# A change to a kernel

A Trainium2 kernel in Tile for eight cores. Each change is traced through the code before it is run; then its result is given, and at the end why.

## The inputs

From the reference program:

~~~python
kernel_name = 'mk_metaformer_d1_conv_nchw256_43d981'
~~~

The reference program's inputs, by name, type and shape, before any split over the cores:

~~~text
x: bfloat16 [4, 256, 64, 64]
L0_conv_w_off0: bfloat16 [27, 256, 3, 3]
L0_conv_b_off0: bfloat16 [27]
L0_conv_w0: bfloat16 [256, 256, 3, 3]
L0_conv_b0: bfloat16 [256]
L0_conv_w_off1: bfloat16 [27, 256, 3, 3]
L0_conv_b_off1: bfloat16 [27]
L0_conv_w1: bfloat16 [256, 256, 3, 3]
L0_conv_b1: bfloat16 [256]
L0_conv_w_off2: bfloat16 [27, 256, 3, 3]
L0_conv_b_off2: bfloat16 [27]
L0_conv_w2: bfloat16 [256, 256, 3, 3]
L0_conv_b2: bfloat16 [256]
L0_ffn_gate_w: bfloat16 [256, 8]
L0_ffn_gate_b: bfloat16 [8]
L0_ffn_W1: bfloat16 [8, 256, 512]
L0_ffn_b1: bfloat16 [8, 512]
L0_ffn_W2: bfloat16 [8, 512, 256]
L0_ffn_b2: bfloat16 [8, 256]
~~~

## The kernel

This version passes the check below.

~~~python
import numpy as np
import ml_dtypes
import concourse.bass as bass
import concourse.tile as tile
from concourse import mybir
from concourse.kernels import custom_comms
from concourse.kernels.custom_comms.mesh import tile_mesh_allgather_device
BF = mybir.dt.bfloat16
F32 = mybir.dt.float32
ACT = mybir.ActivationFunctionType
ALU = mybir.AluOpType
AX = mybir.AxisListType
TOK = 2048
CH = 512
ST = 256
NS = 8
ORDER = (0, 7, 1, 6, 2, 5, 3, 4)
LA = 3
PAIRS = [[0, 1], [2, 3], [4, 5], [6, 7]]
def input_shard_spec():
    return {"x": (("core_a", "core_b"), None, None, None)}
def geom(layer):
    if layer == 0:
        rows, cols, halo, pitch = 12, 10, 4, 66
        ws, step = [8] + [4] * 13 + [6], 4
    else:
        rows, cols, halo, pitch = 8, 16, 2, 64
        ws, step = [14, 13, 12, 13, 14], 12
    blocks, x0 = [], -1
    for i, w in enumerate(ws):
        blocks.append((x0, w, i * step))
        x0 += w
    return rows, cols, halo, pitch, step, blocks
ROW_B, ROW_P, ROW_C, KROWS = 96, 97, 105, 106
P = 4 * 64 + 4
def constants():
    su = np.zeros((KROWS, 2, 3, 128), np.float32)
    sm = np.zeros((KROWS, 3, 96), np.float32)
    b27 = np.zeros((27, 672), np.float32)
    for ch in range(18):
        b27[ch, 2 * 128 + 96 + ch] = 1
        for j in range(3):
            su[32 * j + ch, :, 2, 96 + ch] = 1
    for k in range(9):
        g, a = divmod(k, 3)
        for r in range(32):
            col = 32 * a + r
            ch = 2 * k + 1 if r < 16 else 2 * k
            b27[ch, g * 128 + col] = 1
            for j in range(3):
                su[32 * j + ch, :, g, col] = 1
            for v in range(2):
                su[ROW_P + 4 * v + (a if r < 16 else 3), v, g, col] = 1
            if r < 16:
                su[ROW_C, :, g, col] = -r
                sm[ROW_C, g, col] = 40.0
            else:
                su[ROW_C, :, g, col] = (g - 1) - (r - 16)
                b27[18 + k, 384 + g * 96 + col] = 1
                for j in range(3):
                    sm[32 * j + 18 + k, g, col] = 1
    pos = np.zeros((10, 32, 64), np.float32)
    pos[0] = 1
    pos[9] = 1
    for v in range(2):
        rows, cols, halo, pitch, step, blocks = geom(v)
        start = {}
        for (x0, nx, wx0) in blocks:
            for x in range(x0, x0 + nx):
                start[x] = wx0
        for kx in range(3):
            for x in range(64):
                pos[1 + 4 * v + kx, :, x] = x + kx - 1 - start[x + kx - 1]
        for y in range(32):
            pos[4 + 4 * v, y, :] = y % 4 + halo
    tri = np.zeros((8, 8), np.float32)
    for e in range(8):
        for f in range(e):
            tri[e, f] = 1.0
    parts = [("ident", np.eye(128, dtype=np.float32)), ("su", su.reshape(KROWS, -1)), ("sm", sm.reshape(KROWS, -1)),
             ("b27", b27),
             ("tri", np.broadcast_to(tri.reshape(1, 64), (128, 64)))]
    tot = sum(p.shape[1] for _, p in parts)
    buf = np.zeros((128, tot), np.float32)
    off, o = {}, 0
    for n, p in parts:
        buf[:p.shape[0], o:o + p.shape[1]] = p
        off[n] = (o, o + p.shape[1], p.shape[0])
        o += p.shape[1]
    return buf.astype(ml_dtypes.bfloat16), off, pos.reshape(10, TOK).astype(ml_dtypes.bfloat16)
def kernel(tc, ins, outs):
    nc = tc.nc
    out = outs[0]
    pid = nc.partition_id()
    half = pid % 2
    cbuf, coff, cpos = constants()
    c_all = nc.inline_tensor(cbuf, name="c_all")
    c_pos = nc.inline_tensor(cpos, name="c_pos")
    HB = [geom(i)[2] * 64 for i in range(3)]
    PT = [geom(i)[3] for i in range(3)]
    HALO = [geom(i)[2] for i in range(3)]
    Lx = [nc.dram_tensor(f"lrow{i}", [(32 + 2 * HALO[i]) * PT[i], 256], BF) for i in range(3)]
    EE = [None] + [nc.dram_tensor(f"edge{i}", [6 * HB[i], 256], BF) for i in (1, 2)]
    SND = [None] + [nc.dram_tensor(f"send{i}", [2 * HB[i], 256], BF) for i in (1, 2)]
    Hd = [nc.dram_tensor(f"hat{j}", [32, 9 * P], BF) for j in range(4)]
    cw_d = [nc.dram_tensor(f"cwd{c}", [8, CH], BF) for c in range(4)]
    from contextlib import ExitStack
    with tc.sbuf_pool(name="const", bufs=1) as cp, tc.sbuf_pool(name="keep", bufs=1) as kp, \
            tc.psum_pool(name="ps", bufs=1) as pp:
        def pst(shape, dt, tag, bufs):
            return pp.tile(shape, dt, name=tag, tag=tag, bufs=bufs)
        call = cp.tile([128, cbuf.shape[1]], BF, name="call")
        nc.sync.dma_start(out=call[:], in_=c_all[:, :])
        x_c = kp.tile([128, 2, TOK], BF, name="x_c")
        xv = ins["x"].rearrange("b (cc p) h w -> p cc (b h w)", p=128)
        xh = kp.tile([128, 2, 256], BF, name="xh")
        nc.sync.dma_start(out=xh[:], in_=xv[:, :, bass.ds(32 * 64 - half * 256, 256)])
        for o in (0, 3, 1, 2):
            nc.sync.dma_start(out=x_c[:, :, o * CH:(o + 1) * CH], in_=xv[:, :, bass.ds(half * TOK + o * CH, CH)])
        def cst(n):
            a, b, r = coff[n]
            return call[0:r, a:b]
        ident = call[:, coff["ident"][0]:coff["ident"][1]]
        tri = cst("tri")
        gp = kp
        wp_ = kp
        vstack = ExitStack()
        vp = vstack.enter_context(tc.sbuf_pool(name="conv", bufs=1))
        hi = vp.tile([KROWS, TOK], BF, name="hi")
        nc.sync.dma_start(out=hi[96:106, :], in_=c_pos[:, :])
        mhalf = cp.tile([128, 4], F32, name="mhalf")
        nc.vector.memset(mhalf[:], -0.5)
        zer = cp.tile([128, 585], BF, name="zer")
        nc.vector.memset(zer[:], 0.0)
        amax = cp.tile([114, 3, ST], BF, name="amax")
        nc.vector.memset(amax[96:114], 0.0)
        hrow = HALO[0] * PT[0]
        nc.gpsimd.dma_start(out=Lx[0][bass.ds(half * (36 * PT[0]), 128), :], in_=zer[:, 0:256])
        nc.gpsimd.dma_start(out=Lx[0][bass.ds(half * (36 * PT[0]) + 128, 128), :], in_=zer[:, 0:256])
        nc.gpsimd.dma_start(out=Lx[0][bass.ds(half * (36 * PT[0]) + 256, 8), :], in_=zer[0:8, 0:256])
        l0 = Lx[0][:, :]
        nc.gpsimd.dma_start(out=bass.AP(l0.tensor, l0.offset + 64 * 256, [[66 * 256, 40], [1, 512]]), in_=zer[0:40, 0:512])
        for j in range(4):
            nc.gpsimd.dma_start(out=Hd[j][:, :].rearrange("r (q f) -> (r q) f", q=4), in_=zer[:])
        def late_zeros():
            for i in (1, 2):
                for b0 in (0, 5):
                    nc.gpsimd.dma_start(out=EE[i][b0 * HB[i]:(b0 + 1) * HB[i], :], in_=zer[:, 0:256])
        WT, WO, SU, SM, BB = {}, {}, {}, {}, {}
        def load_off_weights(i):
            woraw = vp.tile([27, 2304], BF, name="woraw", tag="woraw")
            nc.sync.dma_start(out=woraw[:], in_=ins[f"L0_conv_w_off{i}"].rearrange("o c a b -> o (c a b)"))
            bo = vp.tile([27, 1], BF, name="bo", tag="bo", bufs=2)
            nc.sync.dma_start(out=bo[:], in_=ins[f"L0_conv_b_off{i}"].rearrange("(o u) -> o u", u=1))
            bb = vp.tile([128, 2], F32, name="bb", tag="bb", bufs=2)
            nc.gpsimd.dma_start(out=bb[:], in_=ins[f"L0_conv_b{i}"].rearrange("(oc p) -> p oc", p=128))
            wo = vp.tile([128, 2, 9, 32], BF, name="wo", tag="wo", bufs=2)
            nc.vector.memset(wo[:], 0.0)
            wv = woraw[:].rearrange("o (c k) -> o k c", k=9)
            for cc in range(2):
                ps = pst([128, 9, 32], BF, "tp", 2)
                for k in range(9):
                    nc.tensor.transpose(ps[:, k, 0:27], wv[:, k, cc * 128:(cc + 1) * 128], ident[0:27, 0:27])
                nc.vector.tensor_copy(wo[:, cc, :, 0:27], ps[:, :, 0:27])
            v = 0 if i == 0 else 1
            su = vp.tile([KROWS, 3 * 128], BF, name="su", tag="su", bufs=2)
            sm = vp.tile([KROWS, 3 * 96], BF, name="sm", tag="sm", bufs=2)
            nc.vector.tensor_copy(su[:], cst("su")[:, v * 384:(v + 1) * 384])
            nc.vector.tensor_copy(sm[:], cst("sm"))
            for dst, a, n in ((su, 0, 384), (sm, 384, 288)):
                pb = pst([1, 384], F32, "tp", 2)
                nc.tensor.matmul(pb[:, 0:n], bo[:], cst("b27")[:, a:a + n], start=True, stop=True)
                nc.vector.tensor_copy(dst[96:97, :], pb[:, 0:n])
            WO[i], SU[i], SM[i], BB[i] = wo, su, sm, bb
        WRAW = {}
        def fetch_conv_weights(i):
            WRAW[i] = wp_.tile([128, 2, 2304], BF, name="wraw", tag="wraw")
            nc.sync.dma_start(out=WRAW[i][:], in_=ins[f"L0_conv_w{i}"].rearrange("(oc p) c a b -> p oc (c a b)", p=128))
        def load_conv_weights(i):
            wraw = WRAW[i]
            wt = wp_.tile([128, 2, 9, 256], BF, name="wt", tag="wt", bufs=2)
            WT[i] = wt
            for cc in range(2):
                for k0 in range(0, 9, 3):
                    ps = pst([128, 3, 256], BF, "tp", 2)
                    for k in range(3):
                        for oc in range(2):
                            wv = wraw[:, oc, :].rearrange("o (c k) -> o k c", k=9)
                            nc.tensor.transpose(ps[:, k, oc * 128:(oc + 1) * 128], wv[:, k0 + k, cc * 128:(cc + 1) * 128], ident)
                    nc.any.tensor_copy(wt[:, cc, k0:k0 + 3, :], ps[:])
                    yield
        def ln_tok(pool, src, ntile, eps, tokbuf):
            mv = pool.tile([128, ntile, 2], F32, name="ln_mv", tag="ln_mv", bufs=3)
            rs = pool.tile([128, ntile], F32, name="ln_rs", tag="ln_rs", bufs=3)
            nm = pool.tile([128, ntile], F32, name="ln_nm", tag="ln_nm", bufs=3)
            ps = pst([128, ntile, 256], BF, "tp", 2)
            for t in range(ntile):
                for cc in range(2):
                    nc.tensor.transpose(ps[:, t, cc * 128:(cc + 1) * 128], src(cc, t), ident)
            for t in range(ntile):
                st = pool.tile([128, 6], F32, name="ln_st", tag="ln_st", bufs=3)
                nc.vector.bn_stats(st[:], ps[:, t, :])
                nc.vector.bn_aggr(mv[:, t, :], st[:])
            nc.gpsimd.tensor_scalar(rs[:], mv[:, :, 1], eps, None, ALU.add)
            nc.gpsimd.tensor_tensor(rs[:], rs[:], mhalf[:, 0:ntile], ALU.pow)
            nc.gpsimd.tensor_tensor(nm[:], mv[:, :, 0], rs[:], ALU.mult)
            nc.gpsimd.tensor_scalar(nm[:], nm[:], -1.0, None, ALU.mult)
            for t in range(ntile):
                nc.scalar.activation(tokbuf[:, t, :], ps[:, t, :], ACT.Identity, bias=nm[:, t:t + 1], scale=rs[:, t:t + 1])
        FC = {}
        FC[0] = wp_.tile([128, 2, 34, 64], BF, name="fc", tag="fc", bufs=2)
        tokh = vp.tile([128, 2, 256], BF, name="tokh")
        ln_tok(vp, lambda cc, t: xh[:, cc, t * 128:(t + 1) * 128], 2, 1e-6, tokh)
        def put_rows(i, row, n, tile_, eng):
            for t in range(n):
                dst = Lx[i][:, :]
                eng.dma_start(out=bass.AP(dst.tensor, dst.offset + (row + 2 * t) * PT[i] * 256, [[PT[i] * 256, 2], [256, 64], [1, 256]]), in_=tile_[:, t, :])
        for t in range(2):
            for q in range(2):
                nc.sync.dma_start(out=Lx[0][bass.ds((1 - half) * (36 * 66) + (2 * t + q) * 66, 64), :], in_=tokh[64 * q:64 * q + 64, t, :])
        def norm_strip(s_):
            tok = vp.tile([128, 2, 256], BF, name="tok", tag="tok", bufs=3)
            ln_tok(vp, lambda cc, t: x_c[:, cc, s_ * ST + t * 128:s_ * ST + (t + 1) * 128], 2, 1e-6, tok)
            put_rows(0, 4 + 4 * s_, 2, tok, nc.sync)
            ps = pst([128, 2, 256], BF, "tp", 2)
            for t in range(2):
                for cc in range(2):
                    nc.tensor.transpose(ps[:, cc, t * 128:(t + 1) * 128], tok[:, t, cc * 128:(cc + 1) * 128], ident)
            nc.any.tensor_copy(FC[0][:, :, 1 + 4 * s_:5 + 4 * s_, :], ps[:].rearrange("p cc (y x) -> p cc y x", x=64))
        def edges(i):
            hb = HB[i]
            hal = vp.tile([128, 256], BF, name="hal", tag="hal")
            if i == 0:
                nc.sync.dma_start(out=hal[0:64, :], in_=Lx[0][3 * 66:3 * 66 + 64, :])
                nc.sync.dma_start(out=hal[64:128, :], in_=Lx[0][36 * 66:36 * 66 + 64, :])
            else:
                nc.sync.dma_start(out=hal[0:64, :], in_=EE[i][bass.ds(half * (2 * hb) + hb - 64, 64), :])
                nc.sync.dma_start(out=hal[64:128, :], in_=EE[i][bass.ds(half * (2 * hb) + 3 * hb, 64), :])
                nc.sync.dma_start(out=Lx[i][0:hb, :], in_=EE[i][bass.ds(half * (2 * hb), hb), :])
                nc.sync.dma_start(out=Lx[i][hb + TOK:2 * hb + TOK, :], in_=EE[i][bass.ds(half * (2 * hb) + 3 * hb, hb), :])
            ps = pst([128, 2, 128], BF, "tp", 2)
            for cc in range(2):
                nc.tensor.transpose(ps[:, cc, :], hal[:, cc * 128:(cc + 1) * 128], ident)
            nc.vector.tensor_copy(FC[i][:, :, 0, :], ps[:, :, 0:64])
            nc.vector.tensor_copy(FC[i][:, :, 33, :], ps[:, :, 64:128])
        SS, WN, SAMP = {}, {}, {}
        cnt = [0]
        def stage_a(i, s_):
            rows, cols, halo, pitch, step, blocks = geom(i)
            nb, wp = len(blocks), rows * cols
            fc, wo = FC[i], WO[i]
            sl = slice(s_ * ST, (s_ + 1) * ST)
            pso = pst([128, ST], F32, "b", 2)
            for kx in (1, 0, 2):
                dx = kx - 1
                xa, xb = max(0, -dx), 64 - max(0, dx)
                for cc in range(2):
                    for ky in range(3):
                        pv = pso[32 * ky:32 * ky + 32, :].rearrange("p (y x) -> p y x", x=64)
                        nc.tensor.matmul(pv[:, :, xa:xb], wo[:, cc, 3 * ky + kx, :],
                                         fc[:, cc, 4 * s_ + ky:4 * s_ + ky + 4, xa + dx:xb + dx],
                                         start=(kx == 1 and cc == 0), stop=(kx == 2 and cc == 1), skip_group_check=True)
            nc.scalar.copy(hi[0:96, sl], pso[0:96, :])
            H = vp.tile([96, 3, ST], BF, name="H", tag="H", bufs=3)
            hs_ = hi[:, sl]
            pu = pst([128, 2, ST], F32, "b", 2)
            p2 = pst([128, 2, ST], F32, "b", 2)
            for g in range(3):
                m = 96 if g < 2 else 114
                nc.tensor.matmul(pu[0:96, g, :] if g < 2 else p2[0:114, 0, :], SU[i][:, g * 128:g * 128 + m], hs_, start=True, stop=True)
            pm = pst([128, 2, ST], F32, "b", 2)
            for g in range(3):
                nc.tensor.matmul(pm[0:96, g, :] if g < 2 else p2[0:96, 1, :], SM[i][:, g * 96:(g + 1) * 96], hs_, start=True, stop=True)
            a = vp.tile([114, 3, ST], BF, name="ha", tag="ha", bufs=2)
            m = vp.tile([96, 3, ST], BF, name="hm", tag="hm", bufs=2)
            nc.scalar.activation(a[0:96, 0:2, :], pu[0:96], ACT.Abs)
            nc.scalar.activation(a[0:114, 2, :], p2[0:114, 0, :], ACT.Abs)
            nc.scalar.activation(m[:, 2, :], p2[0:96, 1, :], ACT.Sigmoid)
            nc.scalar.activation(m[:, 0:2, :], pm[0:96], ACT.Sigmoid)
            nc.vector.tensor_scalar(H[:], a[0:96], 1.0, 0.0, ALU.subtract, ALU.min)
            nc.vector.tensor_tensor(H[:], H[:], m[:], ALU.mult)
            hd = Hd[cnt[0] % 4][:, :]
            cnt[0] += 1
            F = 9 * P
            def hap(off, ap):
                return bass.AP(hd.tensor, hd.offset + off, ap)
            for g in range(3):
                nc.sync.dma_start(out=hap(3 * g * P, [[P + 1, 3], [F, 32], [1, ST]]), in_=H[:, g, :])
            nc.vector.tensor_tensor(amax[96:114, i, :], amax[96:114, i, :], a[96:114, 2, :], ALU.max)
            Ex = vp.tile([128, F], BF, name="Ex", tag="Ex", bufs=2)
            nc.sync.dma_start(out=Ex[0:wp, :], in_=hap(0, [[0, rows], [F, cols], [1, F]]))
            S = vp.tile([128, F], BF, name="S", tag="S", bufs=5)
            nc.sync.dma_start(out=S[0:wp, :], in_=hap(16 * F, [[F, rows], [0, cols], [1, F]]))
            nc.vector.tensor_tensor(S[0:wp], Ex[0:wp], S[0:wp], ALU.mult)
            SS[i, s_] = S
            w = vp.tile([128, nb, 256], BF, name="win", tag="win", bufs=3)
            src = Lx[i][:, :]
            base = src.offset + 4 * s_ * pitch * 256
            if nb < rows:
                for bi in range(nb):
                    nc.gpsimd.dma_start(out=w[0:wp, bi, :],
                                        in_=bass.AP(src.tensor, base + step * bi * 256, [[pitch * 256, rows], [256, cols], [1, 256]]))
            else:
                for r in range(rows):
                    nc.gpsimd.dma_start(out=w[cols * r:cols * (r + 1), :, :],
                                        in_=bass.AP(src.tensor, base + r * pitch * 256, [[256, cols], [256 * step, nb], [1, 256]]))
            WN[i, s_] = w
        def stage_s(i, s_):
            rows, cols, halo, pitch, step, blocks = geom(i)
            wp = rows * cols
            samp = vp.tile([128, 2, 9, 264], BF, name="samp", tag="samp", bufs=2)
            SAMP[i, s_] = samp
            w, S = WN[i, s_], SS[i, s_]
            groups = []
            for bi, b in enumerate(blocks):
                if not groups or sum(x[1] for _, x in groups[-1]) + b[1] > 14:
                    groups.append([])
                groups[-1].append((bi, b))
            Sv = S[0:wp].rearrange("p (k t) -> p k t", k=9)
            for gr in groups:
                xs, nt = gr[0][1][0], sum(x[1] for _, x in gr)
                for cc in range(2):
                    ps = pst([128, CH], F32, "s", 3)
                    pv = ps[:, 0:36 * nt].rearrange("p (k y x) -> p k y x", y=4, x=nt)
                    for bi, (x0, nx, wx0) in gr:
                        rhs = Sv[:, :, x0 + 1:x0 + 2]
                        rhs = bass.AP(rhs.tensor, rhs.offset, [list(rhs.ap[0]), [P, 9], [64, 4], [1, nx]])
                        nc.tensor.matmul(pv[:, :, :, x0 - xs:x0 - xs + nx], w[0:wp, bi, cc * 128:(cc + 1) * 128], rhs, start=True, stop=True)
                    dst = samp[:, cc, :, :].rearrange("p k (y x) -> p k y x", x=66)[:, :, :, xs + 1:xs + 1 + nt]
                    if cc == 0:
                        nc.scalar.copy(dst, pv)
                    else:
                        nc.vector.tensor_copy(dst, pv)
                    yield
        def stage_c(i, s_):
            samp, wt, bb = SAMP[i, s_], WT[i], BB[i]
            sl = slice(s_ * ST, (s_ + 1) * ST)
            if i < 2 and s_ == ORDER[0]:
                FC[i + 1] = wp_.tile([128, 2, 34, 64], BF, name="fc", tag="fc", bufs=2)
            ps = pst([128, 2, ST], F32, "c", 1)
            for oc in range(2):
                n = 0
                for k in range(9):
                    for cc in range(2):
                        nc.tensor.matmul(ps[:, oc, :], wt[:, cc, k, oc * 128:(oc + 1) * 128], samp[:, cc, k, :].rearrange("p (y x) -> p y x", x=66)[:, :, k % 3:k % 3 + 64], start=(n == 0), stop=(n == 17))
                        n += 1
                        yield
            for oc in range(2):
                if i < 2:
                    nc.scalar.activation(FC[i + 1][:, oc, 1 + 4 * s_:5 + 4 * s_, :], ps[:, oc, :].rearrange("p (y x) -> p y x", x=64), ACT.Relu, bias=bb[:, oc:oc + 1])
                else:
                    rl = vp.tile([128, ST], BF, name="rl", tag="rl", bufs=2)
                    nc.scalar.activation(rl[:], ps[:, oc, :], ACT.Relu, bias=bb[:, oc:oc + 1])
                    nc.gpsimd.tensor_tensor(x_c[:, oc, sl], rl[:], x_c[:, oc, sl], ALU.add)
            if i == 2:
                return
            tok = vp.tile([128, 2, 256], BF, name="tok", tag="tok", bufs=3)
            ps = pst([128, 2, 256], BF, "tp", 2)
            for t in range(2):
                y = 1 + 4 * s_ + 2 * t
                for cc in range(2):
                    nc.tensor.transpose(ps[:, t, cc * 128:(cc + 1) * 128], FC[i + 1][:, cc, y:y + 2, :].rearrange("p y x -> p (y x)"), ident)
            nc.any.tensor_copy(tok[:], ps[:])
            if s_ == 0:
                nc.gpsimd.dma_start(out=SND[i + 1][0:128, :], in_=tok[:, 0, :])
            if s_ == 7:
                nc.gpsimd.dma_start(out=SND[i + 1][128:256, :], in_=tok[:, 1, :])
                custom_comms.collective(tc, "AllGather", ALU.bypass, PAIRS, ins=[SND[i + 1][:, :]],
                                        outs=[EE[i + 1][HB[i + 1]:5 * HB[i + 1], :]])
            nc.gpsimd.dma_start(out=Lx[i + 1][HB[i + 1] + s_ * ST:HB[i + 1] + (s_ + 1) * ST, :].rearrange("(t p) c -> p t c", p=128), in_=tok[:])
        def weave(a, b, nb_):
            for _ in a:
                for _ in range(nb_):
                    next(b, None)
            for _ in b:
                pass
        gw = gp.tile([128, 2, 8], BF, name="gw")
        gb = gp.tile([1, 8], BF, name="gb")
        ones1 = gp.tile([1, 128], BF, name="ones1")
        b1 = gp.tile([128, 8, 4], F32, name="b1")
        b1r = gp.tile([32, 128], BF, name="b1r")
        b2 = gp.tile([8, 256], BF, name="b2")
        def gate_consts():
            nc.sync.dma_start(out=gw[:], in_=ins["L0_ffn_gate_w"].rearrange("(dc p) e -> p dc e", p=128))
            nc.sync.dma_start(out=gb[:], in_=ins["L0_ffn_gate_b"].rearrange("(u e) -> u e", u=1))
            nc.vector.memset(ones1[:], 1.0)
            nc.sync.dma_start(out=b1r[:], in_=ins["L0_ffn_b1"].rearrange("e (hc p) -> (e hc) p", p=128))
            psb = pst([128, 32], BF, "tp", 2)
            nc.tensor.transpose(psb[:], b1r[:], ident[0:32, 0:32])
            nc.vector.tensor_copy(b1[:].rearrange("p e h -> p (e h)"), psb[:])
            nc.sync.dma_start(out=b2[:], in_=ins["L0_ffn_b2"][:, :])
        W1, W2 = {}, {}
        def put_expert(e, flat):
            W1[e] = flat[:, 0:1024].rearrange("p (dc h) -> p dc h", dc=2)
            W2[e] = flat[:, 1024:2048].rearrange("p (hc d) -> p hc d", hc=4)
            nc.sync.dma_start(out=W1[e], in_=ins["L0_ffn_W1"][e, :, :].rearrange("(dc p) h -> p dc h", p=128))
            nc.sync.dma_start(out=W2[e], in_=ins["L0_ffn_W2"][e, :, :].rearrange("(hc p) d -> p hc d", p=128))
        XN, CWT, CWB = {}, {}, {}
        def base(c, t):
            return (c if t < 2 else 7 - c) * ST + (t % 2) * 128
        def gate(c):
            tok = gp.tile([128, 4, 256], BF, name="ftok", tag="ftok", bufs=2)
            ln_tok(gp, lambda cc, t: x_c[:, cc, base(c, t):base(c, t) + 128], 4, 1e-5, tok)
            xn = gp.tile([128, 2, CH], BF, name="xn", tag="xn", bufs=4)
            for q in range(2):
                ps = pst([128, 2, 256], BF, "tp", 2)
                for t in range(2):
                    for cc in range(2):
                        nc.tensor.transpose(ps[:, cc, t * 128:(t + 1) * 128], tok[:, 2 * q + t, cc * 128:(cc + 1) * 128], ident)
                nc.any.tensor_copy(xn[:, :, q * 256:(q + 1) * 256], ps[:])
            psl = pst([128, 4, 8], F32, "tp", 2)
            for t in range(4):
                for cc in range(2):
                    nc.tensor.matmul(psl[:, t, :], xn[:, cc, t * 128:(t + 1) * 128], gw[:, cc, :], start=(cc == 0), stop=False)
                nc.tensor.matmul(psl[:, t, :], ones1[:], gb[:], start=False, stop=True)
            lg = gp.tile([128, 4, 8], F32, name="lg", tag="lg", bufs=2)
            nc.vector.tensor_copy(lg[:], psl[:])
            mx = gp.tile([128, 4], F32, name="mx", tag="mx", bufs=2)
            nc.vector.reduce_max(mx[:], lg[:], axis=AX.X)
            ex = gp.tile([128, 4, 8], F32, name="exl", tag="exl", bufs=2)
            nc.vector.tensor_tensor(ex[:], lg[:], mx[:].unsqueeze(2).to_broadcast((128, 4, 8)), ALU.subtract)
            nc.scalar.activation(ex[:], ex[:], ACT.Exp)
            sm_ = gp.tile([128, 4], F32, name="sme", tag="sme", bufs=2)
            nc.vector.reduce_sum(sm_[:], ex[:], axis=AX.X)
            nc.vector.reciprocal(sm_[:], sm_[:])
            nc.vector.tensor_tensor(ex[:], ex[:], sm_[:].unsqueeze(2).to_broadcast((128, 4, 8)), ALU.mult)
            gt = gp.tile([128, 4, 8, 8], F32, name="gt", tag="gt", bufs=2)
            eq = gp.tile([128, 4, 8, 8], F32, name="eq", tag="eq", bufs=2)
            B4 = (128, 4, 8, 8)
            pf = ex[:].unsqueeze(2).to_broadcast(B4)
            pe = ex[:].unsqueeze(3).to_broadcast(B4)
            nc.vector.tensor_tensor(gt[:], pf, pe, ALU.is_gt)
            nc.vector.tensor_tensor(eq[:], pf, pe, ALU.is_equal)
            nc.vector.tensor_tensor(eq[:], eq[:], tri.rearrange("p (e f) -> p e f", f=8).unsqueeze(1).to_broadcast(B4), ALU.mult)
            nc.vector.tensor_add(gt[:], gt[:], eq[:])
            rk = gp.tile([128, 4, 8], F32, name="rk", tag="rk", bufs=2)
            nc.vector.reduce_sum(rk[:], gt[:], axis=AX.X)
            nc.vector.tensor_scalar(rk[:], rk[:], 1.5, None, ALU.is_lt)
            cw = gp.tile([128, 4, 8], BF, name="cw", tag="cw", bufs=2)
            nc.vector.tensor_tensor(cw[:], ex[:], rk[:], ALU.mult)
            cwT = gp.tile([8, CH], BF, name="cwT", tag="cwT", bufs=4)
            ps = pst([8, 512], BF, "tp", 2)
            for t in range(4):
                nc.tensor.transpose(ps[:, t * 128:(t + 1) * 128], cw[:, t, :], ident)
            nc.vector.tensor_copy(cwT[:], ps[:])
            nc.sync.dma_start(out=cw_d[c][:, :], in_=cwT[:])
            XN[c], CWT[c] = xn, cwT
        items = [(i, s_) for i in range(3) for s_ in ORDER]
        load_off_weights(0)
        norm_strip(0)
        norm_strip(1)
        edges(0)
        stage_a(0, 0)
        norm_strip(7)
        norm_strip(6)
        stage_a(0, 7)
        fetch_conv_weights(0)
        norm_strip(2)
        stage_a(0, 1)
        for _ in load_conv_weights(0):
            pass
        for s_ in (5, 3, 4):
            norm_strip(s_)
        late_zeros()
        prep = iter(())
        for n in range(len(items) + 1):
            sgen = stage_s(*items[n]) if n < len(items) else iter(())
            cgen = stage_c(*items[n - 1]) if n > 0 else iter(())
            weave(sgen, cgen, 3)
            if n + LA < len(items):
                if (n + LA) % 8 == 0:
                    edges((n + LA) // 8)
                stage_a(*items[n + LA])
            if n in (0, 8):
                fetch_conv_weights(n // 8 + 1)
            if n in (1, 9):
                load_off_weights(n // 8 + 1)
            if n in (2, 10):
                prep = load_conv_weights(n // 8 + 1)
            next(prep, None)
            next(prep, None)
            if n == 14:
                w01 = wp_.tile([128, 2, 2304], BF, name="wraw", tag="wraw")
                put_expert(0, w01[:, 0, :])
                put_expert(1, w01[:, 1, :])
                gate_consts()
            if n == 17:
                w23 = wp_.tile([128, 2, 9, 256], BF, name="wt", tag="wt", bufs=2)
                w45 = wp_.tile([128, 2, 34, 64], BF, name="fc", tag="fc", bufs=2)
                for q in range(2):
                    put_expert(2 + q, w23[:, q, :, :].rearrange("p a b -> p (a b)"))
                    put_expert(4 + q, w45[:, q, :, :].rearrange("p a b -> p (a b)"))
                w67 = wp_.tile([128, 2, 2048], BF, name="w67")
                for q in range(2):
                    put_expert(6 + q, w67[:, q, :])
            if n >= 18 and n % 2 == 0:
                gate((n - 18) // 2)
        vstack.close()
        with tc.sbuf_pool(name="ffn", bufs=1, reuse_waits="tile") as fp:
            def spread(c):
                cwb = fp.tile([128, 8, CH], BF, name="cwb", tag="cwb", bufs=2)
                src = cw_d[c][:, :]
                nc.sync.dma_start(out=cwb[:], in_=bass.AP(src.tensor, src.offset, [[0, 128], [1, 8 * CH]]))
                CWB[c] = cwb
            def experts(c):
                xn, cwT, cwb = XN[c], CWT[c], CWB[c]
                acc = [pst([128, CH], F32, "b", 2) for _ in range(2)]
                for dc in range(2):
                    nc.tensor.matmul(acc[dc][:], b2[:, dc * 128:(dc + 1) * 128], cwT[:], start=True, stop=False)
                for e in range(8):
                    hs = fp.tile([128, 4, CH], BF, name="hs", tag="hs", bufs=3)
                    for hc in range(4):
                        ps = pst([128, CH], F32, "s", 3)
                        for dc in range(2):
                            nc.tensor.matmul(ps[:], W1[e][:, dc, hc * 128:(hc + 1) * 128], xn[:, dc, :], start=(dc == 0), stop=(dc == 1))
                        nc.scalar.activation(hs[:, hc, :], ps[:], ACT.Gelu, bias=b1[:, e, hc:hc + 1])
                        nc.vector.tensor_tensor(hs[:, hc, :], hs[:, hc, :], cwb[:, e, :], ALU.mult)
                    for dc in range(2):
                        for hc in range(4):
                            nc.tensor.matmul(acc[dc][:], W2[e][:, hc, dc * 128:(dc + 1) * 128], hs[:, hc, :],
                                             start=False, stop=(e == 7 and hc == 3))
                ot = fp.tile([128, 2 * CH], BF, name="ot", tag="ot", bufs=2)
                for dc in range(2):
                    for j, s_ in enumerate((c, 7 - c)):
                        nc.vector.tensor_add(ot[:, dc * CH + j * ST:dc * CH + (j + 1) * ST], x_c[:, dc, s_ * ST:(s_ + 1) * ST],
                                             acc[dc][:, j * ST:(j + 1) * ST])
                every = fp.tile([128, 8, 2 * CH], BF, name="every", tag="every", bufs=2)
                tile_mesh_allgather_device(tc, every[:], ot[:], "R p f -> S p R f", replica_groups=[list(range(8))])
                for b in range(4):
                    for hf in range(2):
                        for j, s_ in enumerate((c, 7 - c)):
                            y0 = 32 * hf + 4 * s_
                            nc.sync.dma_start(out=out[b, :, y0:y0 + 4, :].rearrange("(dc p) h w -> p dc (h w)", p=128),
                                              in_=every[:, 2 * b + hf, :].rearrange("p (dc t) -> p dc t", dc=2)[:, :, j * ST:(j + 1) * ST])
            for c in range(2):
                spread(c)
            for c in range(4):
                if c >= 2:
                    spread(c)
                experts(c)
~~~

## The check

Each version is built for the chip and then run in the instruction-level simulator with its race detector on. The run must end, and the outputs must be finite and agree with the reference within bounds. A version can fail by a data race, a semaphore race, a deadlock, NaN or inf, wrong values, a read of memory that it has not written, or a refusal by the build. The simulator fills memory that was never written with NaN and refuses most reads of bytes that still belong to an earlier tile. Tile gives a tile its slot at its first write; tiles of one tag take their slots in the order in which the code first writes them, while other ready work may be reordered; a deadlock over slots is found when the kernel is built. The race detector takes semaphore waits and drains, with what follows from them, as order. Queue order serves between TensorE's matmuls and transposes, except in the row-tile case below; on another engine it does not order a compute instruction's write after an earlier compute instruction's read, whatever the distance. It also counts as data races, when nothing orders them, two engines on one PSUM bank and 32-partition quadrant, reads included; two matmuls from different row tiles of one tiling mode into one bank and quadrant; and two Pool instructions in which different Q7 cores both read or both write the same 16 partitions, the cores being counted from each operand's start partition. A wait on an engine's compute instruction covers its earlier compute instructions. Most reads of SBUF or PSUM bytes last written under another tensor's name are refused, padding included.

## Change 1, to the kernel above

~~~diff
--- before.py
+++ after.py
@@ -96,6 +96,10 @@
     cbuf, coff, cpos = constants()
     c_all = nc.inline_tensor(cbuf, name="c_all")
     c_pos = nc.inline_tensor(cpos, name="c_pos")
+    sides = np.zeros((256, 2), np.float32)
+    sides[0:128, 1] = 1
+    sides[128:256, 0] = 1
+    c_side = nc.inline_tensor(sides, name="c_side")
     HB = [geom(i)[2] * 64 for i in range(3)]
     PT = [geom(i)[3] for i in range(3)]
     HALO = [geom(i)[2] for i in range(3)]
@@ -115,6 +119,8 @@
         xv = ins["x"].rearrange("b (cc p) h w -> p cc (b h w)", p=128)
         xh = kp.tile([128, 2, 256], BF, name="xh")
         nc.sync.dma_start(out=xh[:], in_=xv[:, :, bass.ds(32 * 64 - half * 256, 256)])
+        side = cp.tile([128, 2], F32, name="side")
+        nc.sync.dma_start(out=side[:], in_=c_side[bass.ds(half * 128, 128), :])
         for o in (0, 3, 1, 2):
             nc.sync.dma_start(out=x_c[:, :, o * CH:(o + 1) * CH], in_=xv[:, :, bass.ds(half * TOK + o * CH, CH)])
         def cst(n):
@@ -135,13 +141,10 @@
         amax = cp.tile([114, 3, ST], BF, name="amax")
         nc.vector.memset(amax[96:114], 0.0)
         hrow = HALO[0] * PT[0]
-        nc.gpsimd.dma_start(out=Lx[0][bass.ds(half * (36 * PT[0]), 128), :], in_=zer[:, 0:256])
-        nc.gpsimd.dma_start(out=Lx[0][bass.ds(half * (36 * PT[0]) + 128, 128), :], in_=zer[:, 0:256])
-        nc.gpsimd.dma_start(out=Lx[0][bass.ds(half * (36 * PT[0]) + 256, 8), :], in_=zer[0:8, 0:256])
         l0 = Lx[0][:, :]
-        nc.gpsimd.dma_start(out=bass.AP(l0.tensor, l0.offset + 64 * 256, [[66 * 256, 40], [1, 512]]), in_=zer[0:40, 0:512])
+        nc.scalar.dma_start(out=bass.AP(l0.tensor, l0.offset + 64 * 256, [[66 * 256, 40], [1, 512]]), in_=zer[0:40, 0:512])
         for j in range(4):
-            nc.gpsimd.dma_start(out=Hd[j][:, :].rearrange("r (q f) -> (r q) f", q=4), in_=zer[:])
+            nc.scalar.dma_start(out=Hd[j][:, :].rearrange("r (q f) -> (r q) f", q=4), in_=zer[:])
         def late_zeros():
             for i in (1, 2):
                 for b0 in (0, 5):
@@ -215,13 +218,16 @@
             for t in range(n):
                 dst = Lx[i][:, :]
                 eng.dma_start(out=bass.AP(dst.tensor, dst.offset + (row + 2 * t) * PT[i] * 256, [[PT[i] * 256, 2], [256, 64], [1, 256]]), in_=tile_[:, t, :])
-        for t in range(2):
-            for q in range(2):
-                nc.sync.dma_start(out=Lx[0][bass.ds((1 - half) * (36 * 66) + (2 * t + q) * 66, 64), :], in_=tokh[64 * q:64 * q + 64, t, :])
+        tokT = vp.tile([128, 2, 256], BF, name="tokT")
+        tokB = vp.tile([128, 2, 256], BF, name="tokB")
+        nc.vector.tensor_scalar(tokT[:], tokh[:], side[:, 0:1], None, ALU.mult)
+        nc.vector.tensor_scalar(tokB[:], tokh[:], side[:, 1:2], None, ALU.mult)
+        put_rows(0, 0, 2, tokT, nc.scalar)
+        put_rows(0, 36, 2, tokB, nc.scalar)
         def norm_strip(s_):
             tok = vp.tile([128, 2, 256], BF, name="tok", tag="tok", bufs=3)
             ln_tok(vp, lambda cc, t: x_c[:, cc, s_ * ST + t * 128:s_ * ST + (t + 1) * 128], 2, 1e-6, tok)
-            put_rows(0, 4 + 4 * s_, 2, tok, nc.sync)
+            put_rows(0, 4 + 4 * s_, 2, tok, nc.scalar)
             ps = pst([128, 2, 256], BF, "tp", 2)
             for t in range(2):
                 for cc in range(2):
@@ -229,18 +235,19 @@
             nc.any.tensor_copy(FC[0][:, :, 1 + 4 * s_:5 + 4 * s_, :], ps[:].rearrange("p cc (y x) -> p cc y x", x=64))
         def edges(i):
             hb = HB[i]
-            hal = vp.tile([128, 256], BF, name="hal", tag="hal")
+            ps = pst([128, 2, 128], BF, "tp", 2)
             if i == 0:
-                nc.sync.dma_start(out=hal[0:64, :], in_=Lx[0][3 * 66:3 * 66 + 64, :])
-                nc.sync.dma_start(out=hal[64:128, :], in_=Lx[0][36 * 66:36 * 66 + 64, :])
+                for cc in range(2):
+                    nc.tensor.transpose(ps[:, cc, 0:64], tokT[64:128, 1, cc * 128:(cc + 1) * 128], ident[64:128, 64:128])
+                    nc.tensor.transpose(ps[:, cc, 64:128], tokB[0:64, 0, cc * 128:(cc + 1) * 128], ident[0:64, 0:64])
             else:
+                hal = vp.tile([128, 256], BF, name="hal", tag="hal")
                 nc.sync.dma_start(out=hal[0:64, :], in_=EE[i][bass.ds(half * (2 * hb) + hb - 64, 64), :])
                 nc.sync.dma_start(out=hal[64:128, :], in_=EE[i][bass.ds(half * (2 * hb) + 3 * hb, 64), :])
                 nc.sync.dma_start(out=Lx[i][0:hb, :], in_=EE[i][bass.ds(half * (2 * hb), hb), :])
                 nc.sync.dma_start(out=Lx[i][hb + TOK:2 * hb + TOK, :], in_=EE[i][bass.ds(half * (2 * hb) + 3 * hb, hb), :])
-            ps = pst([128, 2, 128], BF, "tp", 2)
-            for cc in range(2):
-                nc.tensor.transpose(ps[:, cc, :], hal[:, cc * 128:(cc + 1) * 128], ident)
+                for cc in range(2):
+                    nc.tensor.transpose(ps[:, cc, :], hal[:, cc * 128:(cc + 1) * 128], ident)
             nc.vector.tensor_copy(FC[i][:, :, 0, :], ps[:, :, 0:64])
             nc.vector.tensor_copy(FC[i][:, :, 33, :], ps[:, :, 64:128])
         SS, WN, SAMP = {}, {}, {}
@@ -446,20 +453,23 @@
             nc.sync.dma_start(out=cw_d[c][:, :], in_=cwT[:])
             XN[c], CWT[c] = xn, cwT
         items = [(i, s_) for i in range(3) for s_ in ORDER]
+        order = ExitStack()
+        order.enter_context(tc.manual_schedule(engines={mybir.EngineType.SP, mybir.EngineType.Pool}))
         load_off_weights(0)
         norm_strip(0)
         norm_strip(1)
         edges(0)
-        stage_a(0, 0)
+        fetch_conv_weights(0)
         norm_strip(7)
         norm_strip(6)
+        stage_a(0, 0)
+        norm_strip(2)
         stage_a(0, 7)
-        fetch_conv_weights(0)
-        norm_strip(2)
+        norm_strip(5)
         stage_a(0, 1)
         for _ in load_conv_weights(0):
             pass
-        for s_ in (5, 3, 4):
+        for s_ in (3, 4):
             norm_strip(s_)
         late_zeros()
         prep = iter(())
@@ -479,22 +489,25 @@
                 prep = load_conv_weights(n // 8 + 1)
             next(prep, None)
             next(prep, None)
-            if n == 14:
-                w01 = wp_.tile([128, 2, 2304], BF, name="wraw", tag="wraw")
-                put_expert(0, w01[:, 0, :])
-                put_expert(1, w01[:, 1, :])
+            if n == 13:
                 gate_consts()
-            if n == 17:
-                w23 = wp_.tile([128, 2, 9, 256], BF, name="wt", tag="wt", bufs=2)
-                w45 = wp_.tile([128, 2, 34, 64], BF, name="fc", tag="fc", bufs=2)
-                for q in range(2):
-                    put_expert(2 + q, w23[:, q, :, :].rearrange("p a b -> p (a b)"))
-                    put_expert(4 + q, w45[:, q, :, :].rearrange("p a b -> p (a b)"))
-                w67 = wp_.tile([128, 2, 2048], BF, name="w67")
-                for q in range(2):
-                    put_expert(6 + q, w67[:, q, :])
+            if n in (14, 15):
+                if n == 14:
+                    w01 = wp_.tile([128, 2, 2304], BF, name="wraw", tag="wraw")
+                put_expert(n - 14, w01[:, n - 14, :])
+            if n in (17, 18):
+                if n == 17:
+                    w23 = wp_.tile([128, 2, 9, 256], BF, name="wt", tag="wt", bufs=2)
+                    w45 = wp_.tile([128, 2, 34, 64], BF, name="fc", tag="fc", bufs=2)
+                    w67 = wp_.tile([128, 2, 2048], BF, name="w67")
+                put_expert(n - 15, w23[:, n - 17, :, :].rearrange("p a b -> p (a b)"))
+            if n in (19, 20):
+                put_expert(n - 15, w45[:, n - 19, :, :].rearrange("p a b -> p (a b)"))
+            if n in (21, 22):
+                put_expert(n - 15, w67[:, n - 21, :])
             if n >= 18 and n % 2 == 0:
                 gate((n - 18) // 2)
+        order.close()
         vstack.close()
         with tc.sbuf_pool(name="ffn", bufs=1, reuse_waits="tile") as fp:
             def spread(c):
~~~

### Trace

1. Hunks in the diff's order.
 - `c_side`: a [256, 2] fp32 inline DRAM constant.
 - `side`: a [128, 2] fp32 SBUF tile, loaded on SP from rows `half*128`.
 - Three Pool DMAs that zeroed 264 rows of `Lx[0]` are removed. The pad-column zeroing and the four `Hd` zeroings move to the ACT queue.
 - `tokT`, `tokB`: two masked copies of `tokh`, stored by `put_rows(0, 0, ...)` and `put_rows(0, 36, ...)` on ACT. The four dynamic stores go.
 - `norm_strip` stores on ACT.
 - `edges(0)` transposes `tokT`/`tokB` directly into a "tp" PSUM tile. `hal` stays for i = 1, 2.
 - `manual_schedule` for SP and Pool; the prologue is reordered.
 - Expert loads are spread over n = 14, 15 and 17 to 22; `gate_consts` moves to n = 13.

2. Are the masks the right way round? `sides[0:128, 1] = 1` and `sides[128:256, 0] = 1`. For half = 0, `side[:,0]` = 0 and `side[:,1]` = 1, so `tokT` = 0 and `tokB` = `tokh`. `xh` starts at 2048 - 0, image rows 32..35, which is the bottom halo. For half = 1, `xh` starts at 1792, rows 28..31, the top halo; `tokT` = `tokh` and `tokB` = 0. The old code stored at row `(1-half)*36`, the same places. Correct.

3. Is every byte of `Lx[0]` still written? It has 40 rows of pitch 66. `put_rows(0, 0, 2, ...)` writes rows 0..3, columns 0..63; `put_rows(0, 36, 2, ...)` rows 36..39; the eight strips rows 4..35. Columns 64 and 65 come from the DMA with step 66*256, 40 rows and 512 elements. Its last element ends at (64 + 39*66 + 2)*256 = 2640*256, the exact end of the tensor. The writes are disjoint, and the window of strip 7 reads rows 28..39 only. The removed zeroing leaves no hole.

4. Are the multiplies legal? `nc.vector.tensor_scalar(tokT[:], tokh[:], side[:, 0:1], None, ALU.mult)` has one SBUF tensor input and an fp32 [128,1] scalar, both starting at partition 0. The Trainium skill's VectorE page allows a [P,1] scalar at its own dtype. `tokh` is fully written by `ln_tok`, and `side` by its load. Legal.

5. `edges(0)`, addresses. `tokT[64:128, 1, ...]` holds halo row 3 (t = 1, second 64 tokens), the row just above the shard. `tokB[0:64, 0, ...]` holds halo row 0 below it. They go to `ps[:, cc, 0:64]` and `ps[:, cc, 64:128]`, then to FC rows 0 and 33. The old code fetched `Lx[0]` rows 3 and 36, so the values match. Identities `ident[64:128, 64:128]` and `ident[0:64, 0:64]` are true 64×64 identities on the partitions of their data. The counts are even, so the two-byte transpose pairs are whole words.

6. `edges(0)`, tile positions. The question is which rows of the array each transpose uses. Each contracts over K = 64 partitions: the first over 64..127, the second over 0..63. Both give 128 output partitions. The TensorE page says that the row position follows from where the operands start in SBUF, so the positions are row 64 and row 0, with the same 64-row by 128-column tile size. That is one tiling mode and two row tiles.

7. Where do they write? `ps` is [128, 2, 128] bf16, 512 bytes per partition, inside one 2 KiB bank. All four transposes write all 128 partitions of it, hence all four quadrants of the same bank. The order is row 64, row 0, row 64, row 0. They address disjoint columns, but the PSUM page says that two TensorE writes from different row tiles into one bank and quadrant collide, and that software must synchronise them.

8. Does anything order them? No wait is written between them, and none has another engine's result in between: all inputs (`tokT`, `tokB`, `ident`) can be ready at once, and the first reader of `ps` is `nc.vector.tensor_copy(FC[i][:, :, 0, :], ps[:, :, 0:64])`, after all four. Tile gives two TensorE instructions queue order only, and the check excepts row tiles from that order. A first transpose may wait on `tokT` and a second on `tokB`, but a wait on VectorE for `tokB` covers VectorE work, not the completion of the first transpose. The suspicion stands. The old code had one full-height transpose per `cc`, with K = 128, and no such pair.

9. Could an intervening instruction separate them? `manual_schedule` names only SP and Pool. Other ready PE work may be placed between, but no printed line forces any such work between, and plain PE work would bring no wait for the preceding transpose.

10. Could the fixed order on SP and Pool deadlock at build before that? The code order must release each slot before its reuse.
 - `win` has 3 buffers: three `stage_a` calls run before the loop, and at trip n `stage_a(n+3)` follows `stage_s(n)`, which reads the oldest. `S` (5) and `Ex` (2) are looser or freed at once.
 - `wraw`: fetch 0 is read by `load_conv_weights(0)` before n = 0, where fetch 1 comes. Fetch 2 at n = 8 follows the generator of n = 2..4. `w01` at n = 14 follows the generator of n = 10..12.
 - `wt`: `w23` takes the slot of `WT[1]`, last read at n = 16 by `stage_c(1, 4)`, and is written at 17 and 18.
 - `fc`: `w45` takes the slot of `FC[1]`, last read by `stage_c(0, 4)` and `stage_a(1, 4)` by n = 12, and is written at 19 and 20.
 - The collective for layer 1 is issued at n = 2 and read by `edges(1)` at n = 5.
 Every wait points backwards in code order, so no cycle shows.

11. Prologue order: `stage_a(0, 0)` needs strips 0, 1 and edges; `stage_a(0, 7)` needs 6, 7; `stage_a(0, 1)` needs 0..2; the loop's strip 6 at n = 0 needs 5..7. All precede. `late_zeros` precedes `edges(1)`.

12. Late loads: `gate_consts` at n = 13 precedes `gate(0)` at n = 18. Experts 6 and 7 are loaded at n = 21 and 22, before `experts(0)`. `W1`/`W2` use 2048 elements of slots with 2304, 2304, 2176 and 2048. No read outruns its write.

13. Weighing: masks, coverage, slots and order close. The one fault is in `edges(0)`: alternating transposes from row tiles 64 and 0 into one "tp" bank, in all quadrants, with only queue order between them. It does not depend on the schedule and is met early. The forecast is a data race on a PSUM bank.

Verdict before the run: it fails with a data race (chance of passing: 7 in 100).

### Result

The version failed with a data race.

~~~text
concourse.bass_interp.WorkerRaceCondition: Worker process crashed during simulation: 1 (exit code 1), 2 (exit code 1), 3 (exit code 1), 4 (exit code 1), 5 (exit code 1), 6 (exit code 1), 7 (exit code 1), 8 (exit code 1)
Worker 1 raised bass_rust.PsumBankConflict: PSUM bank conflict (core 0): PE WRITE(tp_273) and the earlier PE WRITE(tp_273) both use PSUM bank 1, partitions 0-31, and nothing orders them: the earlier instruction is PE instruction #82 and engine PE is only synchronized with PE instructions through #72. PSUM collision: two Tensor Engine matmuls from different row tiles (stationary operands at SBUF partitions 64 and 0, tiling mode 64x128) write the same PSUM bank quadrant (partitions 0-127 and 0-127) without ordering. The PE array runs different row tiles of one tiling mode concurrently; on trn2 t [cut]
Prior Instruction I-274 :  PE Matmult out=[dt.bfloat16@tp_273_set:[[256, 128], [1, 64]]] in=[dt.bfloat16@call_110_set+122944:[[1920, 64], [1, 64]], dt.bfloat16@tokT_159_set+33024:[[512, 64], [1, 128]]] start_tensor_calc=True stop_tensor_calc=True is_transpose=True tile_size=(64, 128) tile_position=(64, 0) ldweights=False  layer=timed_kernel
Current Instruction I-275 :  PE Matmult out=[dt.bfloat16@tp_273_set+64:[[256, 128], [1, 64]]] in=[dt.bfloat16@call_110_set:[[1920, 64], [1, 64]], dt.bfloat16@tokB_160_set:[[512, 64], [1, 128]]] start_tensor_calc=True stop_tensor_calc=True is_transpose=True tile_size=(64, 128) tile_position=(0, 0) ldweights=False  layer=timed_kernel
Prior Instruction Traceback:
File "kernel.py", line 461, in kernel
edges(0)
File "kernel.py", line 241, in edges
nc.tensor.transpose(ps[:, cc, 0:64], tokT[64:128, 1, cc * 128:(cc + 1) * 128], ident[64:128, 64:128])
~~~

## Trying a fix

Steps 6 to 8 found this fault. PE instruction #82 (I-274, `tokT`, position (64, 0)) and I-275 (`tokB`, position (0, 0)) write `tp_273` in bank 1, with PE synchronized only through #72. Each row tile needs its own "tp" tile; `edges(0)` is the only printed place that mixes two.

~~~diff
--- before.py
+++ after.py
@@ -236,10 +236,12 @@
         def edges(i):
             hb = HB[i]
-            ps = pst([128, 2, 128], BF, "tp", 2)
             if i == 0:
-                for cc in range(2):
-                    nc.tensor.transpose(ps[:, cc, 0:64], tokT[64:128, 1, cc * 128:(cc + 1) * 128], ident[64:128, 64:128])
-                    nc.tensor.transpose(ps[:, cc, 64:128], tokB[0:64, 0, cc * 128:(cc + 1) * 128], ident[0:64, 0:64])
+                for row, src, a, t in ((0, tokT, 64, 1), (33, tokB, 0, 0)):
+                    ps = pst([128, 2, 64], BF, "tp", 2)
+                    for cc in range(2):
+                        nc.tensor.transpose(ps[:, cc, :], src[a:a + 64, t, cc * 128:(cc + 1) * 128], ident[a:a + 64, a:a + 64])
+                    nc.vector.tensor_copy(FC[i][:, :, row, :], ps[:])
             else:
+                ps = pst([128, 2, 128], BF, "tp", 2)
                 hal = vp.tile([128, 256], BF, name="hal", tag="hal")
                 nc.sync.dma_start(out=hal[0:64, :], in_=EE[i][bass.ds(half * (2 * hb) + hb - 64, 64), :])
@@ -249,6 +251,6 @@
                 for cc in range(2):
                     nc.tensor.transpose(ps[:, cc, :], hal[:, cc * 128:(cc + 1) * 128], ident)
-            nc.vector.tensor_copy(FC[i][:, :, 0, :], ps[:, :, 0:64])
-            nc.vector.tensor_copy(FC[i][:, :, 33, :], ps[:, :, 64:128])
+                nc.vector.tensor_copy(FC[i][:, :, 0, :], ps[:, :, 0:64])
+                nc.vector.tensor_copy(FC[i][:, :, 33, :], ps[:, :, 64:128])
         SS, WN, SAMP = {}, {}, {}
         cnt = [0]
~~~

Each "tp" tile now receives transposes from one row tile only, and two live tiles never share a bank. Reuse of a slot waits for the copy that reads it. The tag keeps two buffers, so the eight PSUM banks stay as they were, and each copy depends only on its own transposes, so no cycle over slots arises. The remaining risk is a fault that the early stop hid, in the fixed SP and Pool order or the later expert loads; steps 10 to 12 make that unlikely. Chance of passing: 85 in 100.

The patched version passed the check.

The pass confirms the cause and the count of PSUM slots, and no second fault showed, though the patched version was not run on a chip. The patch cures the fault: the two row tiles no longer share a bank, and no wait is put between them. It keeps the direct transposes of `tokT` and `tokB`. It gives up one slot: `edges(0)` now takes two "tp" tiles, which is all the buffers of that tag, where it took one.

## Why change 1 failed

The rule is in the Trainium skill's PSUM page: different row tiles may not write one bank at once, and software must order them. Queue order does not serve here. Before the change one full-height transpose per `cc`, with the whole `ident`, kept both in a single row tile. A chip is exposed too: that page measured error 1004 or silently wrong sums for such matmul writes; this transpose pair was not run on one.

The trace in hindsight. The forecast of a data race was right, by the right cause. Steps 6 to 8 decided it, and they hold.

The bound on `FC[1]` in step 10 holds: `stage_c(0, 4)` runs at n = 8 and writes and reads `FC[1]`; `stage_a(1, 4)`, item 15, runs where n + 3 = 15, so at n = 12. `w45` is the fourth "fc" tile of two slots and takes the slot of the second, `FC[1]`, which it writes only at n = 19 and 20.

The pass of the patched version settles, in the simulator, the doubts on masks, coverage and manual order.

To carry over. When a transpose or matmul is cut to part of the partitions, compare the start partitions of its operands with those of its neighbours writing the same PSUM bank and 32-partition quadrant: different row tiles of one tiling mode need a wait for the earlier one's completion or an explicit drain between them, or separate banks or quadrants, since TensorE queue order does not cover them.
